# A change to a kernel

A Trainium2 kernel in Tile for eight cores. Each change is traced through the code before it is run; then its result is given, and at the end why.

## The inputs

From the reference program:

~~~python
kernel_name = 'mk_decoder_postln_d1_seqx_r8_7327cc'
~~~

The reference program's inputs, by name, type and shape, before any split over the cores:

~~~text
x: bfloat16 [4, 256, 128]
ctx_1024: bfloat16 [4, 1601, 128]
fside_BxSxS2_0: bfloat16 [4, 256, 1601]
mask_Bx1x1xS2_ff0: bfloat16 [4, 1, 1, 1601]
L0_attn_Wqkv: bfloat16 [384, 128]
L0_attn_Wo: bfloat16 [128, 128]
L0_xattn_Wq: bfloat16 [4, 128, 16, 64]
L0_xattn_Wk: bfloat16 [4, 128, 16, 64]
L0_xattn_Wv: bfloat16 [4, 128, 16, 64]
L0_xattn_Wo: bfloat16 [4, 16, 64, 128]
L0_xattn_Wth: bfloat16 [4, 1, 32]
L0_xattn_bth: bfloat16 [4, 32]
L0_xattn_Wto: bfloat16 [4, 32, 1]
L0_xattn_bto: bfloat16 [4, 1]
L0_xattn_Wf1: bfloat16 [4, 128, 512]
L0_xattn_bf1: bfloat16 [4, 512]
L0_xattn_Wf2: bfloat16 [4, 512, 128]
L0_xattn_bf2: bfloat16 [4, 128]
L0_ffn_Wg: bfloat16 [8, 128]
L0_ffn_W1: bfloat16 [8, 256, 128]
L0_ffn_W2: bfloat16 [8, 128, 256]
L0_ffn_W3: bfloat16 [8, 256, 128]
~~~

## The kernel

This version passes the check below. Lines that stand in the diff are not repeated here, as marked.

~~~python
# ... lines 1 to 5 stand in the diff
from concourse.kernels.custom_comms.mesh import tile_mesh_allgather_device, tile_mesh_alltoall_device
BF = mybir.dt.bfloat16
F16 = mybir.dt.float16
F32 = mybir.dt.float32
U16 = mybir.dt.uint16
# ... lines 11 to 29 stand in the diff
    pos = np.arange(256, dtype=np.float32)
    freqs = np.exp(-math.log(10000.0) * np.arange(0, dh, 2, dtype=np.float32) / dh)
    ang = np.repeat(pos[:, None] * freqs[None, :], 2, axis=-1)
    rope = np.zeros((2, 128, 2, 128), np.float32)
    for h in range(2):
        a = ang[h * 128:(h + 1) * 128].T
        rope[h, :, 0, :] = np.tile(np.cos(a), (16, 1))
        rope[h, :, 1, :] = np.tile(np.sin(a), (16, 1))
    cm = np.zeros((2, 128, 2, 128), np.float32)
    for h in range(2):
        for kt in range(2):
            k = kt * 128 + np.arange(128)[:, None]
            q = h * 128 + np.arange(128)[None, :]
            cm[h, :, kt, :] = (k <= q)
# ... lines 44 to 50 stand in the diff
    rope_np, cm_np, hm_np = _tables()
    rope_d = nc.inline_tensor(rope_np, name="rope_tab")
    cm_d = nc.inline_tensor(cm_np, name="causal_tab")
    hm_d = nc.inline_tensor(hm_np, name="head_tab")
    pid = nc.sync.partition_id()
    hsel = nc.sync.snap(pid % 2)
    with tc.sbuf_pool(name="c", bufs=1) as C, tc.sbuf_pool(name="w2", bufs=2) as W2, \
            tc.sbuf_pool(name="wk", bufs=4) as WK, tc.psum_pool(name="ps", bufs=1) as PS:
        def ct(shape, dt, name, tag=None):
            return C.tile(shape, dt, name=name, tag=tag or name)
        def ps_s(shape=(128, 1024), dt=F32):
            return PS.tile(list(shape), dt, name="ps_s", tag="s", bufs=2)
        def ps_m(shape=(128, 512), dt=F32):
            return PS.tile(list(shape), dt, name="ps_m", tag="m", bufs=1)
        x_d = ins["x"]
        xo_b = ct([128, 128], BF, "xo_b")
        xk_b = ct([128, 2, 128], BF, "xk_b")
        wqkv = ct([128, 3, 128], BF, "wqkv")
# ... lines 69 to 86 stand in the diff
        nc.sync.dma_start(out=cmask[:], in_=cm_d[bass.ds(hsel, 1)].rearrange("o p c f -> p (o c) f"))
        nc.sync.dma_start(out=rope_k[:], in_=rope_d[:, :, :, :].rearrange("h p c f -> p h c f"))
        nc.sync.dma_start(out=hmask[:], in_=hm_d[:, :])
        nc.sync.dma_start(out=wo_n[:], in_=ins["L0_attn_Wo"][:, :])
        nc.sync.dma_start(out=ctxn[:, 0:12, :], in_=ins["ctx_1024"][0, 0:1536, :].rearrange("(t p) d -> p t d", p=128))
        nc.sync.dma_start(out=ctxn[0:65, 12, :], in_=ins["ctx_1024"][0, 1536:T2, :])
        mk = ins["mask_Bx1x1xS2_ff0"][0, 0, 0, :]
# ... lines 94 to 119 stand in the diff
        P.affine_select(out=idf[:], in_=idf[:], compare_op=ALU.not_equal, fill=1.0, base=0,
                        pattern=[[-1, 128]], channel_multiplier=1)
        idb = ct([128, 128], BF, "idb")
        V.tensor_copy(idb[:], idf[:])
        onesf = ct([128, 128], F32, "onesf")
        V.memset(onesf[:], 1.0)
        onesb = ct([128, 128], BF, "onesb")
        V.memset(onesb[:], 1.0)
        half = ct([128, 2], F32, "half")
        V.memset(half[:, 0:1], 0.5)
        V.memset(half[:, 1:2], -0.5)
        m32 = ct([128, 32], F32, "m32")
        V.tensor_add(m32[:], idf[:, 0:32], idf[:, 32:64])
        V.tensor_add(m32[:], m32[:], idf[:, 64:96])
        V.tensor_add(m32[:], m32[:], idf[:, 96:128])
        tags = ct([128, 32], U16, "tags")
        for r in range(4):
            for e in range(4):
                V.memset(tags[32 * r:32 * r + 32, 8 * e:8 * e + 8], (4 * (3 - e) + r) * 0x1111)
        w_ = par[:, 0, :]
        b_ = par[:, 1, :]
        o_ = par[:, 2, :]
        absw = ct([128, 128], F32, "absw")
        V.tensor_scalar(absw[:], w_, -1.0, None, ALU.mult)
        V.tensor_tensor(absw[:], absw[:], w_, ALU.max)
        V.tensor_scalar(absw[:], absw[:], 1e-30, None, ALU.max)
        sB = ct([128, 128], F32, "sB")
        V.tensor_scalar(sB[:], w_, 0.0, 2.0, ALU.is_ge, ALU.mult)
        V.tensor_scalar(sB[:], sB[:], -1.0, None, ALU.add)
        stB = ct([128, 128], F32, "stB")
# ... lines 150 to 155 stand in the diff
        gv = gB[:].rearrange("p (a r) -> p r a", r=4)
        for r in range(4):
            P.tensor_copy(G[32 * r:32 * r + 32, :], gv[32 * r:32 * r + 32, r, :])
        def hinge_weights(l):
            hw = W2.tile([128, 8, 128], F16, name=f"hw{l}", tag="hw")
            P.tensor_tensor(
                hw[:].rearrange("p a (q c) -> p a q c", c=32),
                m32[:].unsqueeze(1).unsqueeze(1).to_broadcast([128, 8, 4, 32]),
                G[:, 8 * l:8 * l + 8].unsqueeze(2).unsqueeze(3).to_broadcast([128, 8, 4, 32]), ALU.mult)
            return hw
        rmx = ct([128, 800], BF, "rmx", "g5")
        rmn = ct([128, 800], BF, "rmn")
        for (r_, op) in ((rmx, ALU.max), (rmn, ALU.min)):
            V.tensor_tensor(r_[:], dist[:, 0:800], dist[:, 800:1600], op)
            V.tensor_tensor(r_[:, 0:400], r_[:, 0:400], r_[:, 400:800], op)
            V.tensor_tensor(r_[:, 0:200], r_[:, 0:200], r_[:, 200:400], op)
            V.tensor_tensor(r_[:, 0:1], r_[:, 0:1], dist[:, 1600:1601], op)
        rg = ct([128, 2], F32, "rg")
        V.tensor_reduce(rg[:, 0:1], rmx[:, 0:200], AX.X, ALU.max)
        V.tensor_reduce(rg[:, 1:2], rmn[:, 0:200], AX.X, ALU.min, negate=True)
        D = ct([128, NT, 128], F16, "D")
        V.memset(D[:, 12, :], 0.0)
        pd = ps_s((128, 16, 128), BF)
        for t in range(NT):
            T.transpose(pd[0:TL[t], t, :], dist[:, 128 * t:128 * t + TL[t]], idb[:])
# ... lines 181 to 189 stand in the diff
        T.transpose(pt[:, 4, :], xk_b[:, 0, :], idb[:])
        T.transpose(pt[:, 5, :], xk_b[:, 1, :], idb[:])
        T.transpose(pt[:, 6, :], wo_n[:], idb[:])
        S.copy(wqT[:], pt[:, 0:3, :])
        S.copy(xT[:], pt[:, 3:6, :])
        woT = ct([128, 128], BF, "woT")
        S.copy(woT[:], pt[:, 6, :])
        wrT = ct([128, 2, 64, 2], BF, "wrT")
        wv2 = wqT[:, 0:2, :].rearrange("p a (c two) -> p a c two", two=2)
# ... lines 199 to 206 stand in the diff
        T.matmul(pk[:, 0, :], wqT[:, 1, :], xkT, start=True, stop=True)
        T.matmul(pk[:, 1, :], wr[:, 1, :], xkT, start=True, stop=True)
        T.matmul(pq[:, 2, :], xT[:, 1, :], wqT[:, 2, :], start=True, stop=True)
        T.matmul(pq[:, 3, :], xT[:, 2, :], wqT[:, 2, :], start=True, stop=True)
        qa = ct([128, 2, 128], F32, "qa")
        V.tensor_tensor(qa[:], pq[:, 0:2, :], rope_q[:], ALU.mult)
# ... lines 213 to 219 stand in the diff
        ve = ct([128, 2, 16, 9], BF, "ve")
# ... lines 221 to 236 stand in the diff
                for h in range(8):
                    hh = 8 * hf + h
                    T.matmul(po[:, hh, :], p2[:, h, :], ve[:, kt, hh, :],
                             start=(kt == 0 and hh == 0), stop=(kt == 1), skip_group_check=True)
        rsa = ct([128, 16], F32, "rsa")
        V.reciprocal(rsa[:], po[:, :, 8])
# ... lines 243 to 253 stand in the diff
        V.tensor_tensor(xr[:], py[:], xo_b[:], ALU.add)
        def stats(src):
            st = WK.tile([128, 6], F32, name="st", tag="st")
            V.bn_stats(st[:], src)
            mv = WK.tile([128, 2], F32, name="mv", tag="mv")
            V.bn_aggr(mv[:], st[:])
            return mv
        def layernorm(dst, src):
            mv = stats(src)
            ve_ = WK.tile([128, 1], F32, name="ve_", tag="ve_")
            V.tensor_scalar(ve_[:], mv[:, 1:2], 1e-5, None, ALU.add)
            rs = WK.tile([128, 1], F32, name="rs", tag="rs")
            P.tensor_tensor(rs[:], ve_[:], half[:, 1:2], ALU.pow)
            V.tensor_scalar(dst, src, mv[:, 0:1], rs[:], ALU.subtract, ALU.mult)
        def norm(dst, src):
            mv = stats(src)
            sd = WK.tile([128, 1], F32, name="sd", tag="sd")
            P.tensor_tensor(sd[:], mv[:, 1:2], half[:, 0:1], ALU.pow)
            rs = WK.tile([128, 1], F32, name="rs", tag="rs")
            V.tensor_scalar(rs[:], sd[:], 1e-6, None, ALU.add)
# ... lines 274 to 286 stand in the diff
        V.tensor_scalar(cand[:, 2:3], pr2[:, 1:2], -1.0, None, ALU.mult)
        s4 = ct([128, 32], F32, "s4")
        st4 = ct([128, 32], F32, "st4")
        g4 = ct([128, 32], F32, "g4")
        for l in range(L):
            a = slice(32 * l, 32 * l + 32)
            P.tensor_copy(s4[a, :], sB[a, a])
            P.tensor_copy(st4[a, :], stB[a, a])
            P.tensor_copy(g4[a, :], gB[a, a])
        kn = ct([128, 32], F32, "kn")
        V.tensor_tensor(kn[:], s4[:], st4[:], ALU.mult)
        V.tensor_tensor(kn[:], kn[:], m32[:], ALU.mult)
        V.tensor_reduce(cand[:, 0:1], kn[:], AX.X, ALU.add)
        V.tensor_scalar(cand[:, 0:1], cand[:, 0:1], cand[:, 1:2], cand[:, 2:3], ALU.min, ALU.max)
        fc = ct([128, 3, 32], F32, "fc")
        for i in range(3):
            V.scalar_tensor_tensor(fc[:, i, :], s4[:], cand[:, i:i + 1], st4[:], ALU.mult, ALU.max)
        V.tensor_tensor(fc[:], fc[:], g4[:].unsqueeze(1).to_broadcast([128, 3, 32]), ALU.mult)
        f3 = ct([128, 3], F32, "f3")
# ... lines 306 to 319 stand in the diff
            T.transpose(pc[:, t, 0:TL[t]], ctxn[0:TL[t], t, :], idb[0:TL[t], 0:TL[t]])
        S.copy(ctxT[:, 0:1024], pc[:, 0:8, :].rearrange("p a b -> p (a b)"))
# ... lines 322 to 457 stand in the diff
        x2 = ct([128, 128], F32, "x2")
        layernorm(x2[:], xn[:])
# ... lines 460 to 477 stand in the diff
        m = ps_m((128, 2, 128), BF)
        T.transpose(m[:, 0, :], hl[:, 0, :], idb[:])
        T.transpose(m[:, 1, :], hl[:, 1, :], idb[:])
        x2T = ct([128, 256], BF, "x2T")
        V.tensor_copy(x2T[:], m[:].rearrange("p a b -> p (a b)"))
        xall = ct([128, 8, 256], BF, "xall", "g3")
        tile_mesh_allgather_device(tc, xall[:], x2T[:], "R p c -> S p R c", replica_groups=GROUPS)
        ye = ps_s((128, 8, 128))
        for g in range(4):
            h1 = PS.tile([128, 4, 128], F32, name="h1", tag="a0")
            h3 = PS.tile([128, 4, 128], F32, name="h3", tag="a1")
            for c in range(4):
                T.matmul(h1[:, c, :], w1T[:, 4 * g + c, :], x2T[:, 0:128], start=True, stop=True)
            for c in range(4):
                T.matmul(h3[:, c, :], w3T[:, 4 * g + c, :], x2T[:, 0:128], start=True, stop=True)
            th = Hf[:, 16384 + 4096 * g:16384 + 4096 * g + 1024].bitcast(F32).rearrange("p (a b) -> p a b", b=128)
            S.activation(th, h1[:], AF.Tanh, scale=0.5)
            u = Hf[:, 17408 + 4096 * g:17408 + 4096 * g + 1024].bitcast(F32).rearrange("p (a b) -> p a b", b=128)
            V.scalar_tensor_tensor(u, th, 1.0, h1[:], ALU.add, ALU.mult)
            v = Hf[:, 18432 + 4096 * g:18432 + 4096 * g + 512].rearrange("p (a b) -> p a b", b=128)
            V.tensor_tensor(v, u, h3[:], ALU.mult)
            for e in range(2):
                for c in range(2):
                    ee = 2 * g + e
                    T.matmul(ye[:, ee, :], v[:, 2 * e + c, :], w2T[:, 2 * ee + c, :],
                             start=(c == 0 and ee % 4 == 0), stop=(c == 1), skip_group_check=True)
        wgB = ct([128, 128], BF, "wgB")
        V.tensor_copy(wgB[:], wg[:].to_broadcast([128, 128]))
        sb = ps_s()
        for c in range(2):
            for i in range(2):
                T.matmul(sb[:, 512 * c:512 * c + 512], wgB[:], xall[:, 4 * c:4 * c + 4, 128 * i:128 * i + 128],
                         start=(i == 0), stop=(i == 1))
        pcx = ps_m((128, 8))
        for r in range(8):
            for i in range(2):
                T.matmul(pcx[:, r:r + 1], xall[:, r, 128 * i:128 * i + 128], wg[:],
                         start=(r == 0 and i == 0), stop=(i == 1), skip_group_check=True)
        sc = ct([128, 8], F32, "sc")
        V.tensor_copy(sc[:], pcx[:])
        gm = ct([128, 1], F32, "gm")
        V.tensor_reduce(gm[:], sb[:], AX.X, ALU.max, negate=True)
        cnt = ct([128, 8], F32, "cnt")
        junk = hv(6, 1024)[:, 0, :]
        for r in range(8):
            V.tensor_scalar(junk, sb[:], sc[:, r:r + 1], 0.0, ALU.is_gt, ALU.add, accum_out=cnt[:, r:r + 1])
        ew = ct([128, 8], F32, "ew")
        S.activation(ew[:], sc[:], AF.Exp, bias=gm[:])
        V.scalar_tensor_tensor(ew[:], cnt[:], 127.5, ew[:], ALU.is_lt, ALU.mult)
        es = ct([128, 1], F32, "es")
        V.tensor_reduce(es[:], ew[:], AX.X, ALU.add)
        pes = ps_m((128, 1))
        T.matmul(pes[:], onesf[:], es[:], start=True, stop=True)
        rs = ct([128, 1], F32, "rsw")
        V.reciprocal(rs[:], pes[:])
        V.tensor_scalar(ew[:], ew[:], rs[:], 0.5, ALU.mult, ALU.mult)
        wt = ct([128, 8, 1], F32, "wt")
        tile_mesh_alltoall_device(tc, wt[:], ew[:].unsqueeze(2), replica_groups=GROUPS)
        xf = ct([128, 128], F32, "xf")
        V.tensor_copy(xf[:], x2[:])
        for e in range(8):
            V.scalar_tensor_tensor(xf[:], ye[:, e, :], wt[:, e, :], xf[:], ALU.mult, ALU.add)
        ob_ = ct([128, 128], BF, "ob_")
        layernorm(ob_[:], xf[:])
        oall = ct([128, 8, 128], BF, "oall", "g1")
        tile_mesh_allgather_device(tc, oall[:], ob_[:], "R p c -> S p R c", replica_groups=GROUPS)
        nc.sync.dma_start(out=outs[0][:, :, :].rearrange("b (h p) d -> p (b h) d", p=128), in_=oall[:])
~~~

## The check

Each version is built for the chip and then run in the instruction-level simulator with its race detector on. The run must end, and the outputs must be finite and agree with the reference within bounds. A version can fail by a data race, a semaphore race, a deadlock, NaN or inf, wrong values, a read of memory that it has not written, or a refusal by the build. The simulator fills memory that was never written with NaN and refuses most reads of bytes that still belong to an earlier tile. Tile gives a tile its slot at its first write; tiles of one tag take their slots in the order in which the code first writes them, while other ready work may be reordered; a deadlock over slots is found when the kernel is built. The race detector takes semaphore waits and drains, with what follows from them, as order. Queue order serves between TensorE's matmuls and transposes, except in the row-tile case below; on another engine it does not order a compute instruction's write after an earlier compute instruction's read, whatever the distance. It also counts as data races, when nothing orders them, two engines on one PSUM bank and 32-partition quadrant, reads included; two matmuls from different row tiles of one tiling mode into one bank and quadrant; and two Pool instructions in which different Q7 cores both read or both write the same 16 partitions, the cores being counted from each operand's start partition. A wait on an engine's compute instruction covers its earlier compute instructions. Most reads of SBUF or PSUM bytes last written under another tensor's name are refused, padding included.

## Change 1, to the kernel above

~~~diff
--- before.py
+++ after.py
@@ -1,5 +1,6 @@
 import math
 import numpy as np
+import ml_dtypes
 import concourse.bass as bass
 import concourse.tile as tile
 from concourse import mybir
@@ -11,19 +12,31 @@
 AF = mybir.ActivationFunctionType
 ALU = mybir.AluOpType
 AX = mybir.AxisListType
+EN = mybir.EngineType
 GROUPS = [list(range(8))]
 L = 4
 NT = 13
 T2 = 1601
 TL = [128] * 12 + [65]
 BA = ("core_a", "core_b")
+ALL = ("core_a", "core_b", "hbm")
+NACT0 = 7
+NPOOL0 = 3
+NACT = 2
 def input_shard_spec():
     return {
         "x": (BA, None, None),
         "ctx_1024": (BA, None, None),
         "fside_BxSxS2_0": (BA, "hbm", None),
         "mask_Bx1x1xS2_ff0": (BA, None, None, None),
-        "L0_ffn_Wg": (("core_a", "core_b", "hbm"), None),
+        "L0_ffn_Wg": (ALL, None),
+        "L0_xattn_Wq": (None, None, ALL, None),
+        "L0_xattn_Wk": (None, None, ALL, None),
+        "L0_xattn_Wv": (None, None, ALL, None),
+        "L0_xattn_Wo": (None, ALL, None, None),
+        "L0_ffn_W1": (ALL, None, None),
+        "L0_ffn_W2": (ALL, None, None),
+        "L0_ffn_W3": (ALL, None, None),
     }
 def _tables():
     dh = 8
@@ -44,7 +57,7 @@
     hm = np.zeros((128, 16), np.float32)
     for h in range(16):
         hm[h * 8:(h + 1) * 8, h] = 1.0
-    return rope, cm, hm
+    return rope, cm.astype(ml_dtypes.bfloat16), hm.astype(ml_dtypes.bfloat16)
 def kernel(tc, ins, outs):
     nc = tc.nc
     V, S, P, T = nc.vector, nc.scalar, nc.gpsimd, nc.tensor
@@ -69,18 +82,23 @@
         wo_n = ct([128, 128], BF, "wo_n")
         rope_k = ct([128, 2, 2, 128], F32, "rope_k")
         rope_q = ct([128, 2, 128], F32, "rope_q")
-        cmask = ct([128, 2, 128], F32, "cmask")
-        hmask = ct([128, 16], F32, "hmask")
+        cmask = ct([128, 2, 128], BF, "cmask")
+        hmask = ct([128, 16], BF, "hmask")
         dist = ct([128, T2], BF, "dist", "g2")
         par = ct([128, 3, 128], BF, "par")
         ctxn = ct([128, NT, 128], BF, "ctxn", "g3")
         maskr = ct([16, 128], BF, "maskr")
-        nc.sync.dma_start(out=xk_b[:], in_=x_d[0].rearrange("(t p) d -> p t d", p=128))
+        wown = [WK.tile([128, L, 128], BF, name=f"wown{i}", tag="p", bufs=7) for i in range(4)]
+        eown = WK.tile([128, 6, 128], BF, name="eown", tag="p", bufs=7)
         nc.sync.dma_start(out=dist[:], in_=ins["fside_BxSxS2_0"][0])
         for i, nm in enumerate(("L0_xattn_Wth", "L0_xattn_bth", "L0_xattn_Wto")):
             a = ins[nm]
             a = a[:, :].flatten() if len(a.shape) == 2 else a[:, :, :].flatten()
             nc.sync.dma_start(out=par[:, i, :], in_=a.partition_broadcast(128))
+        for i, nm in enumerate(("Wq", "Wk", "Wv")):
+            nc.sync.dma_start(out=wown[i][:], in_=ins["L0_xattn_" + nm][:, :, :, :].rearrange("l d n h -> d l (n h)"))
+        nc.sync.dma_start(out=wown[3][:], in_=ins["L0_xattn_Wo"][:, :, :, :].rearrange("l n h d -> (n h) l d"))
+        nc.sync.dma_start(out=xk_b[:], in_=x_d[0].rearrange("(t p) d -> p t d", p=128))
         nc.sync.dma_start(out=wqkv[:], in_=ins["L0_attn_Wqkv"][:, :].rearrange("(t p) d -> p t d", p=128))
         nc.sync.dma_start(out=xo_b[:], in_=x_d[0, bass.ds(hsel * 128, 128), :])
         nc.sync.dma_start(out=rope_q[:], in_=rope_d[bass.ds(hsel, 1)].rearrange("o p c f -> p (o c) f"))
@@ -94,26 +112,19 @@
         P.memset(maskr[:], -1e30)
         nc.sync.dma_start(out=maskr[0:12, :], in_=mk[0:1536].rearrange("(t p) -> t p", p=128))
         nc.sync.dma_start(out=maskr[12:13, 0:65], in_=mk[1536:T2].unsqueeze(0))
-        wq_t, wk_t, wv_t, wox_t, wf1_t, wf2_t, bf1_t, bf2_t = [[None] * L for _ in range(8)]
+        nc.sync.dma_start(out=eown[:, 0:2, :], in_=ins["L0_ffn_W1"][0].rearrange("(k p) c -> p k c", p=128))
+        nc.sync.dma_start(out=eown[:, 2:4, :], in_=ins["L0_ffn_W3"][0].rearrange("(k p) c -> p k c", p=128))
+        nc.sync.dma_start(out=eown[:, 4:6, :], in_=ins["L0_ffn_W2"][0].rearrange("c (k h) -> c k h", k=2))
+        wf1_t, wf2_t, bf1_t, bf2_t = [[None] * L for _ in range(4)]
         def load_layer(l):
-            wk_t[l] = W2.tile([128, 1024], BF, name=f"wk{l}", tag="wk", bufs=1)
-            nc.sync.dma_start(out=wk_t[l][:], in_=ins["L0_xattn_Wk"][l].rearrange("d n h -> d (n h)"))
-            wq_t[l] = W2.tile([128, 1024], BF, name=f"wq{l}", tag="wq")
-            nc.sync.dma_start(out=wq_t[l][:], in_=ins["L0_xattn_Wq"][l].rearrange("d n h -> d (n h)"))
-            wv_t[l] = W2.tile([128, 1024], BF, name=f"wv{l}", tag="wv")
-            nc.sync.dma_start(out=wv_t[l][:], in_=ins["L0_xattn_Wv"][l].rearrange("d n h -> d (n h)"))
-            wox_t[l] = W2.tile([128, 8, 128], BF, name=f"wo{l}", tag="wo")
-            nc.sync.dma_start(out=wox_t[l][:], in_=ins["L0_xattn_Wo"][l].rearrange("(a b) h d -> (b h) a d", b=2))
             wf1_t[l] = W2.tile([128, 512], BF, name=f"wf1{l}", tag="wf1")
             nc.sync.dma_start(out=wf1_t[l][:], in_=ins["L0_xattn_Wf1"][l])
             wf2_t[l] = W2.tile([128, 4, 128], BF, name=f"wf2{l}", tag="wf2")
             nc.sync.dma_start(out=wf2_t[l][:], in_=ins["L0_xattn_Wf2"][l].rearrange("(c p) d -> p c d", p=128))
-            bf1_t[l] = W2.tile([128, 512], BF, name=f"bf1{l}", tag="bf1")
-            bf2_t[l] = W2.tile([128, 128], BF, name=f"bf2{l}", tag="bf2")
-            P.memset(bf1_t[l][:], 0.0)
-            P.memset(bf2_t[l][:], 0.0)
-            nc.sync.dma_start(out=bf1_t[l][0:1], in_=ins["L0_xattn_bf1"][l].unsqueeze(0))
-            nc.sync.dma_start(out=bf2_t[l][0:1], in_=ins["L0_xattn_bf2"][l].unsqueeze(0))
+            bf1_t[l] = W2.tile([1, 512], BF, name=f"bf1{l}", tag="bf1")
+            bf2_t[l] = W2.tile([1, 128], BF, name=f"bf2{l}", tag="bf2")
+            nc.sync.dma_start(out=bf1_t[l][:], in_=ins["L0_xattn_bf1"][l].unsqueeze(0))
+            nc.sync.dma_start(out=bf2_t[l][:], in_=ins["L0_xattn_bf2"][l].unsqueeze(0))
         load_layer(0)
         idf = ct([128, 128], F32, "idf")
         P.memset(idf[:], 0.0)
@@ -150,6 +161,8 @@
         V.reciprocal(stB[:], absw[:])
         V.scalar_tensor_tensor(stB[:], stB[:], -1.0, b_, ALU.mult, ALU.mult)
         V.tensor_scalar(stB[:], stB[:], 60000.0, -60000.0, ALU.min, ALU.max)
+        nstB = ct([128, 128], F32, "nstB")
+        V.tensor_scalar(nstB[:], stB[:], -1.0, None, ALU.mult)
         gB = ct([128, 128], F32, "gB")
         V.tensor_tensor(gB[:], absw[:], o_, ALU.mult)
         G = ct([128, 32], F32, "G")
@@ -181,9 +194,52 @@
         V.tensor_copy(D[:, 0:8, :], pd[:, 0:8, :])
         S.copy(D[:, 8:12, :], pd[:, 8:12, :])
         S.copy(D[0:65, 12, :], pd[0:65, 12, :])
+        pw = ps_s((128, 16, 128), BF)
+        for l in range(L):
+            for i in range(3):
+                T.transpose(pw[:, 3 * l + i, :], wown[i][:, l, :], idb[:])
+        wTs = [WK.tile([128, 6, 128], BF, name=f"wT{i}", tag="p", bufs=7) for i in range(2)]
+        S.copy(wTs[0][:, 0:3, :], pw[:, 0:3, :])
+        S.copy(wTs[0][:, 3:6, :], pw[:, 3:6, :])
+        S.copy(wTs[1][:], pw[:, 6:12, :])
+        def fold(l, dst, ps):
+            wT, l3 = wTs[l // 2], 3 * (l % 2)
+            for i in range(2):
+                for j in range(2):
+                    a = slice(64 * j, 64 * j + 64)
+                    if i == 0:
+                        T.matmul(ps[:, j, :], wT[a, l3, :], wT[a, l3 + 1, :], start=True, stop=True)
+                    else:
+                        T.matmul(ps[:, 2 + j, :], wT[a, l3 + 2, :], wown[3][a, l, :], start=True, stop=True)
+        AM = {0: W2.tile([128, 8, 4, 128], BF, name="AM0", tag="AM")}
+        mine0 = ct([128, 4, 128], BF, "mine0")
+        pf = ps_s((128, 8, 128))
+        fold(0, mine0, pf)
+        S.mul(mine0[:, 0:2, :], pf[:, 0:2, :], 0.125)
+        S.copy(mine0[:, 2:4, :], pf[:, 2:4, :])
+        tile_mesh_allgather_device(tc, AM[0][:].rearrange("p r j d -> p r (j d)"), mine0[:].rearrange("p j d -> p (j d)"),
+                                   "R p c -> S p R c", replica_groups=GROUPS)
+        mine1 = ct([128, 18, 128], BF, "mine1", "mine1")
+        for (l, o) in ((1, 0), (2, 0), (3, 0)):
+            pf = ps_s((128, 8, 128))
+            fold(l, None, pf)
+            S.mul(mine1[:, 4 * l - 4:4 * l - 2, :], pf[:, 0:2, :], 0.125)
+            S.copy(mine1[:, 4 * l - 2:4 * l, :], pf[:, 2:4, :])
+        pe = ps_s((128, 16, 128), BF)
+        for i in range(6):
+            T.transpose(pe[:, i, :], eown[:, i, :], idb[:])
+        S.copy(mine1[:, 12:18, :], pe[:, 0:6, :])
+        min_d = nc.dram_tensor("own_weights", [128, 18 * 128], BF)
+        all_d = nc.dram_tensor("all_weights", [8, 128, 18 * 128], BF)
+        nc.sync.dma_start(out=min_d[:, :], in_=mine1[:].rearrange("p a b -> p (a b)"))
+        tile_mesh_allgather_device(tc, all_d[:, :, :], min_d[:, :], replica_groups=GROUPS)
+        def load_am(l):
+            AM[l] = W2.tile([128, 8, 4, 128], BF, name=f"AM{l}", tag="AM")
+            nc.sync.dma_start(out=AM[l][:].rearrange("p r j d -> p r (j d)"),
+                              in_=all_d[:, :, 512 * l - 512:512 * l].rearrange("r p c -> p r c"))
         wqT = ct([128, 3, 128], BF, "wqT")
         xT = ct([128, 3, 128], BF, "xT")
-        pt = PS.tile([128, 8, 128], BF, name="pt", tag="a0")
+        pt = ps_s((128, 16, 128), BF)
         for i in range(3):
             T.transpose(pt[:, i, :], wqkv[:, i, :], idb[:])
         T.transpose(pt[:, 3, :], xo_b[:], idb[:])
@@ -199,8 +255,9 @@
         P.tensor_scalar(wrT[:, :, :, 0], wv2[:, :, :, 1], -1.0, None, ALU.mult)
         P.tensor_copy(wrT[:, :, :, 1], wv2[:, :, :, 0])
         wr = wrT[:].rearrange("p a c two -> p a (c two)")
-        pq = PS.tile([128, 4, 128], F32, name="pq", tag="a1")
-        pk = PS.tile([128, 2, 256], F32, name="pk", tag="a2")
+        pqk = ps_s((128, 8, 128))
+        pq = pqk[:, 0:4, :]
+        pk = pqk[:, 4:8, :].rearrange("p (c a) b -> p c (a b)", c=2)
         T.matmul(pq[:, 0, :], wqT[:, 0, :], xT[:, 0, :], start=True, stop=True)
         T.matmul(pq[:, 1, :], wr[:, 0, :], xT[:, 0, :], start=True, stop=True)
         xkT = xT[:, 1:3, :].rearrange("p a b -> p (a b)")
@@ -213,7 +270,7 @@
         qT = ct([128, 128], BF, "qT")
         V.tensor_tensor(qT[:], qa[:, 0, :], qa[:, 1, :], ALU.add)
         ka = ct([128, 2, 2, 128], F32, "ka", "g5")
-        V.tensor_tensor(ka[:], pk[:].rearrange("p c (h f) -> p c h f", h=2),
+        V.tensor_tensor(ka[:], pk.rearrange("p c (h f) -> p c h f", h=2),
                         rope_k[:].rearrange("p h c f -> p c h f"), ALU.mult)
         kT = ct([128, 2, 128], BF, "kT")
         V.tensor_tensor(kT[:], ka[:, 0], ka[:, 1], ALU.add)
@@ -221,16 +278,18 @@
         V.memset(ve[:, :, :, 8:9], 1.0)
         S.copy(ve[:, :, :, 0:8], pq[:, 2:4, :].rearrange("p t (h c) -> p t h c", c=8))
         qm = ct([128, 16, 128], BF, "qm", "g1")
-        V.tensor_tensor(qm[:], qT[:].unsqueeze(1).to_broadcast([128, 16, 128]),
-                        hmask[:].unsqueeze(2).to_broadcast([128, 16, 128]), ALU.mult)
-        po = PS.tile([128, 16, 9], F32, name="po", tag="a0")
+        for hf in range(2):
+            a = slice(8 * hf, 8 * hf + 8)
+            V.tensor_tensor(qm[:, a, :], qT[:].unsqueeze(1).to_broadcast([128, 8, 128]),
+                            hmask[:, a].unsqueeze(2).to_broadcast([128, 8, 128]), ALU.mult)
+        po = PS.tile([128, 16, 9], F32, name="po", tag="a2")
         for kt in range(2):
             for hf in range(2):
                 s = ps_s()
                 for j in range(2):
                     T.matmul(s[:, 512 * j:512 * j + 512], kT[:, kt, :],
                              qm[:, 8 * hf + 4 * j:8 * hf + 4 * j + 4, :], start=True, stop=True)
-                p = WK.tile([128, 8, 128], BF, name="p", tag="p", bufs=5)
+                p = WK.tile([128, 8, 128], BF, name="p", tag="p", bufs=7)
                 S.activation(p[:].rearrange("p a b -> p (a b)"), s[:], AF.Exp, scale=1.0 / math.sqrt(8.0))
                 p2 = p
                 V.tensor_tensor(p2[:], p[:], cmask[:, kt, :].unsqueeze(1).to_broadcast([128, 8, 128]), ALU.mult)
@@ -243,11 +302,11 @@
         oa = ct([128, 128], BF, "oa")
         V.tensor_tensor(oa[:].rearrange("p (h c) -> p h c", c=8), po[:, :, 0:8],
                         rsa[:].unsqueeze(2).to_broadcast([128, 16, 8]), ALU.mult)
-        ptm = PS.tile([128, 128], BF, name="ptm", tag="a1")
+        ptm = ps_s((128, 128), BF)
         T.transpose(ptm[:], oa[:], idb[:])
         oaT = ct([128, 128], BF, "oaT")
         S.copy(oaT[:], ptm[:])
-        py = PS.tile([128, 128], F32, name="py", tag="a2")
+        py = ps_s((128, 128))
         T.matmul(py[:], oaT[:], woT[:], start=True, stop=True)
         x1 = ct([128, 128], F32, "x1")
         xr = ct([128, 128], F32, "xr")
@@ -274,13 +333,13 @@
             V.reciprocal(rs[:], rs[:])
             V.tensor_scalar(dst, src, mv[:, 0:1], rs[:], ALU.subtract, ALU.mult)
         layernorm(x1[:], xr[:])
-        pr = ps_m((2, 128))
+        pr = ps_s((2, 128))
         T.transpose(pr[:], rg[:], idf[:])
         r1 = ct([2, 1], F32, "r1")
         V.tensor_reduce(r1[:], pr[:], AX.X, ALU.max)
         r2 = ct([2, 2], F32, "r2")
         V.tensor_scalar(r2[:], idf[0:2, 0:2], r1[:], None, ALU.mult)
-        pr2 = ps_m((128, 2))
+        pr2 = ps_s((128, 2))
         T.matmul(pr2[:], onesf[0:2, :], r2[:], start=True, stop=True)
         cand = ct([128, 3], F32, "cand")
         V.tensor_copy(cand[:, 1:2], pr2[:, 0:1])
@@ -306,14 +365,19 @@
         V.tensor_reduce(f3[:], fc[:], AX.X, ALU.add)
         f1 = ct([128, 1], F32, "f1")
         V.tensor_reduce(f1[:], f3[:], AX.X, ALU.max)
-        pr3 = ps_m((1, 128))
+        pr3 = ps_s((1, 128))
         T.transpose(pr3[:], f1[:], idf[:])
         m1 = ct([1, 4], F32, "m1")
         V.tensor_reduce(m1[:], pr3[:].rearrange("p (l k) -> p l k", l=4), AX.X, ALU.max, negate=True)
-        pr4 = ps_m((128, 4))
+        pr4 = ps_s((128, 4))
         T.matmul(pr4[:], onesf[0:1, :], m1[:], start=True, stop=True)
         negm = ct([128, 4], F32, "negm")
-        V.tensor_copy(negm[:], pr4[:])
+        gs = ct([128, 128], F32, "gs")
+        V.tensor_tensor(gs[:], gB[:], stB[:], ALU.mult)
+        corr = ct([128, 4], F32, "corr")
+        V.tensor_reduce(corr[:, 0:1], gs[:, 0:NACT0], AX.X, ALU.add)
+        V.tensor_reduce(corr[:, 1:4], gs[:].rearrange("p (l k) -> p l k", k=32)[:, 1:4, 0:NACT], AX.X, ALU.add)
+        V.tensor_tensor(negm[:], pr4[:], corr[:], ALU.add)
         ctxT = ct([128, NT * 128], BF, "ctxT")
         pc = ps_s((128, 16, 128), BF)
         for t in range(NT):
@@ -322,136 +386,210 @@
         S.copy(ctxT[:, 1024:T2], pc[:].rearrange("p a b -> p (a b)")[:, 1024:T2])
         mrow = ct([16, 1], F32, "mrow")
         V.tensor_reduce(mrow[:], maskr[:], AX.X, ALU.max)
-        pm1 = ps_m((1, 16))
+        pm1 = ps_s((1, 16))
         T.transpose(pm1[:], mrow[:], idf[0:16, 0:16])
         mm1 = ct([1, 1], F32, "mm1")
         V.tensor_reduce(mm1[:], pm1[:], AX.X, ALU.max, negate=True)
-        pm2 = ps_m((128, 1))
+        pm2 = ps_s((128, 1))
         T.matmul(pm2[:], onesf[0:1, :], mm1[:], start=True, stop=True)
         nmx = ct([128, 1], F32, "nmx")
         V.tensor_copy(nmx[:], pm2[:])
-        pm3 = ps_m((128, 16), BF)
+        pm3 = ps_s((128, 16), BF)
         T.transpose(pm3[:], maskr[:], idb[0:16, 0:16])
         wmask = ct([128, 16], F32, "wmask")
         S.activation(wmask[:], pm3[:], AF.Exp, bias=nmx[:])
         ctxe = ct([128, NT, 129], BF, "ctxe")
         V.tensor_copy(ctxe[:, :, 128], wmask[:, 0:NT])
         for t in range(NT):
-            V.tensor_scalar(ctxe[0:TL[t], t, 0:128], ctxn[0:TL[t], t, :], wmask[0:TL[t], t:t + 1], None, ALU.mult)
+            P.tensor_scalar(ctxe[0:TL[t], t, 0:128], ctxn[0:TL[t], t, :], wmask[0:TL[t], t:t + 1], None, ALU.mult)
         H = ct([128, 32, NT * 128], F16, "H")
         Df = D[:].rearrange("p a b -> p (a b)")
-        def hinges(l, split):
-            for k in range(32):
-                c = 32 * l + k
-                V.tensor_scalar(H[:, k, :], Df, sB[:, c:c + 1], stB[:, c:c + 1], ALU.mult, ALU.max)
-        def bias(l):
-            E = W2.tile([128, NT, 128], BF, name=f"E{l}", tag="E")
-            hw = hinge_weights(l)
-            for q in range(4):
-                lo = 512 * q
-                n = 512 if q < 3 else 128
-                m = ps_m()
-                for a in range(8):
-                    T.matmul_sparse(m[:, 0:n], hw[:, a, :], tags[:], H[:, 4 * a:4 * a + 4, lo:lo + n],
-                                    start=(a == 0), stop=(a == 7))
-                S.activation(E[:].rearrange("p a b -> p (a b)")[:, lo:lo + n], m[:, 0:n], AF.Exp, bias=negm[:, l:l + 1])
-            return E
-        qmx = ct([128, 16, 128], BF, "qmx")
-        V.memset(qmx[0:64, 8:16, :], 0.0)
-        V.memset(qmx[64:128, 0:8, :], 0.0)
-        def kT_weights(l):
-            wkT = W2.tile([128, 8, 128], BF, name=f"wkT{l}", tag="wkT")
-            m = ps_m((128, 8, 128), BF)
-            for a in range(8):
-                T.transpose(m[:, a, :], wk_t[l][:, 128 * a:128 * a + 128], idb[:])
-            S.copy(wkT[:], m[:])
-            return wkT
+        def hinge(l, k, eng):
+            c = 32 * l + k
+            if eng is S:
+                S.activation(H[:, k, :], Df, AF.Relu, bias=nstB[:, c:c + 1], scale=sB[:, c:c + 1])
+            else:
+                eng.tensor_scalar(H[:, k, :], Df, sB[:, c:c + 1], stB[:, c:c + 1], ALU.mult, ALU.max)
+        class Bias:
+            LO = (0, 512, 1024, 1536)
+            TAG = ("m", "a0", "a1", "a2")
+            def __init__(self, l, order):
+                self.l, self.order, self.i = l, order, 0
+                self.bank, self.left, self.ready = {}, [8] * 4, []
+                self.hw = hinge_weights(l)
+                self.E = W2.tile([128, NT, 128], BF, name=f"E{l}", tag="E", bufs=1)
+            def fill(self, n):
+                while n > 0 and self.i < len(self.order):
+                    c, a = self.order[self.i]
+                    self.i += 1
+                    n -= 1
+                    lo = self.LO[c]
+                    w = 512 if c < 3 else 128
+                    first = c not in self.bank
+                    if first:
+                        self.bank[c] = PS.tile([128, 512], F32, name=f"bias{c}", tag=self.TAG[c])
+                    self.left[c] -= 1
+                    T.matmul_sparse(self.bank[c][:, 0:w], self.hw[:, a, :], tags[:], H[:, 4 * a:4 * a + 4, lo:lo + w],
+                                    start=first, stop=(self.left[c] == 0))
+                    if self.left[c] == 0:
+                        self.ready.append(c)
+            def exps(self):
+                for c in self.ready:
+                    lo = self.LO[c]
+                    w = 512 if c < 3 else 128
+                    S.activation(self.E[:].rearrange("p a b -> p (a b)")[:, lo:lo + w], self.bank[c][:, 0:w], AF.Exp,
+                                 bias=negm[:, self.l:self.l + 1])
+                self.ready = []
+        class NoBias:
+            def fill(self, n):
+                pass
+            def exps(self):
+                pass
         x = ct([128, 128], F32, "x")
-        V.tensor_copy(x[:], x1[:])
-        def xhatT(src, name):
+        def xhatT(src, name, B, n):
             xh = WK.tile([128, 128], BF, name=name, tag="xh")
             norm(xh[:], src)
+            B.fill(n)
             m = ps_s((128, 128), BF)
             T.transpose(m[:], xh[:], idb[:])
             r = WK.tile([128, 128], BF, name=name + "T", tag="xhT")
             V.tensor_copy(r[:], m[:])
             return r
-        hinges(0, None)
-        E = bias(0)
-        for l in range(L):
-            if l + 1 < L:
-                load_layer(l + 1)
-            wkT = kT_weights(l)
-            xT_ = xhatT(x[:], "xa")
-            pqx = ps_s((128, 8, 128))
-            for a in range(8):
-                T.matmul(pqx[:, a, :], wq_t[l][:, 128 * a:128 * a + 128], xT_[:], start=True, stop=True)
-            V.tensor_scalar(qmx[0:64, 0:8, :], pqx[0:64], 0.125, None, ALU.mult)
-            S.mul(qmx[64:128, 8:16, :], pqx[64:128], 0.125)
+        def queries(l, xT_):
             qt = ct([128, 16, 128], BF, "qt", "g1")
             for hf in range(2):
                 pqt = ps_s((128, 8, 128))
                 for a in range(8):
-                    T.matmul(pqt[:, a, :], wkT[:, a, :], qmx[:, 8 * hf + a, :], start=True, stop=True)
+                    n = 8 * hf + a
+                    T.matmul(pqt[:, a, :], AM[l][:, n // 2, n % 2, :], xT_[:], start=True, stop=True)
                 V.tensor_copy(qt[:, 8 * hf:8 * hf + 4, :], pqt[:, 0:4, :])
                 S.copy(qt[:, 8 * hf + 4:8 * hf + 8, :], pqt[:, 4:8, :])
-            z = ct([128, 8, 128], BF, "z", "g2")
-            for hf in range(2):
-                acc = [PS.tile([128, 3, 129], F32, name=f"acc{i}", tag=f"a{i}") for i in range(3)]
-                for t in range(NT):
-                    tl = TL[t]
-                    s = ps_s()
-                    for j in range(2):
-                        T.matmul(s[0:tl, 512 * j:512 * j + 512], ctxT[:, 128 * t:128 * t + tl],
-                                 qt[:, 8 * hf + 4 * j:8 * hf + 4 * j + 4, :], start=True, stop=True)
-                    p = WK.tile([128, 8, 128], BF, name="p", tag="p", bufs=5)
-                    S.activation(p[0:tl].rearrange("p a b -> p (a b)"), s[0:tl, :], AF.Exp)
-                    p2 = p
-                    eng = P if (t % 2 == 1) else V
-                    eng.tensor_tensor(p2[0:tl], p[0:tl], E[0:tl, t, :].unsqueeze(1).to_broadcast([tl, 8, 128]), ALU.mult)
+            return qt
+        def evac(acc, ob):
+            for i in range(3):
+                n = 3 if i < 2 else 2
+                rd = WK.tile([128, 3], F32, name="rd", tag="rd")
+                V.reciprocal(rd[:, 0:n], acc[i][:, 0:n, 128])
+                V.tensor_tensor(ob[:, 3 * i:3 * i + n, :], acc[i][:, 0:n, 0:128],
+                                rd[:, 0:n].unsqueeze(2).to_broadcast([128, n, 128]), ALU.mult)
+        def project(l, hf, oT, py):
+            for h in range(8):
+                n = 8 * hf + h
+                T.matmul(py, oT[:, h, :], AM[l][:, n // 2, 2 + n % 2, :], start=(h == 0), stop=(h == 7))
+        def attention(l, qt, E):
+            ps, acc, st = {}, {}, {}
+            def front(u):
+                hf, t = divmod(u, NT)
+                tl = TL[t]
+                s = ps_s()
+                for j in range(2):
+                    T.matmul(s[0:tl, 512 * j:512 * j + 512], ctxT[:, 128 * t:128 * t + tl],
+                             qt[:, 8 * hf + 4 * j:8 * hf + 4 * j + 4, :], start=True, stop=True)
+                p = WK.tile([128, 8, 128], BF, name="p", tag="p", bufs=7)
+                S.activation(p[0:tl].rearrange("p a b -> p (a b)"), s[0:tl, :], AF.Exp)
+                eng = P if (u % 2 == 1 and u < 24) else V
+                eng.tensor_tensor(p[0:tl], p[0:tl], E[0:tl, t, :].unsqueeze(1).to_broadcast([tl, 8, 128]), ALU.mult)
+                ps[u] = p
+            def back(u):
+                hf, t = divmod(u, NT)
+                tl = TL[t]
+                if t == 0:
+                    acc[hf] = [PS.tile([128, 3, 129], F32, name=f"acc{i}", tag=f"a{i}") for i in range(3)]
+                for h in range(8):
+                    T.matmul(acc[hf][h // 3][:, h % 3, :], ps[u][0:tl, h, :], ctxe[0:tl, t, :],
+                             start=(t == 0 and h % 3 == 0), stop=(t == NT - 1), skip_group_check=True)
+                del ps[u]
+            more = l + 1 < L
+            todo = [k for k in range(NACT, 32)] if more else []
+            for u in range(2 * NT):
+                front(u)
+                if u <= 16:
+                    if u >= 4:
+                        back(u - 4)
+                elif u >= 18:
+                    back(u - 5)
+                if u == 16:
+                    ob = WK.tile([128, 8, 128], BF, name="ob", tag="ob", bufs=1)
+                    evac(acc[0], ob)
+                if u == 19:
+                    m = ps_m((128, 8, 128), BF)
                     for h in range(8):
-                        T.matmul(acc[h // 3][:, h % 3, :], p2[0:tl, h, :], ctxe[0:tl, t, :],
-                                 start=(t == 0 and h % 3 == 0), stop=(t == NT - 1), skip_group_check=True)
+                        T.transpose(m[:, h, :], ob[:, h, :], idb[:])
+                    oT = WK.tile([128, 8, 128], BF, name="oT", tag="oT", bufs=1)
+                    V.tensor_copy(oT[:, 0:4, :], m[:, 0:4, :])
+                    S.copy(oT[:, 4:8, :], m[:, 4:8, :])
+                if u == 21:
+                    py = ps_m((128, 128))
+                    project(l, 0, oT, py[:])
+                    V.tensor_tensor(x[:], x[:], py[:], ALU.add)
+                if more and u in (1, 11):
+                    hinge(l + 1, 0 if u == 1 else 1, S)
+                n = 0 if u == 16 else (2 if u in (2, 5, 8, 11, 22) else 1)
+                for _ in range(n):
+                    if todo:
+                        hinge(l + 1, todo.pop(0), V)
+            while todo:
+                hinge(l + 1, todo.pop(0), V)
+            for u in range(21, 26):
+                back(u)
+            return acc[1]
+        for k in range(32):
+            e = S if k < NACT0 else (P if k < NACT0 + NPOOL0 else V)
+            hinge(0, k, e)
+        order = [(c, a) for c in (0, 1, 2) for a in range(8)]
+        order = [(c, a) for a in (2, 3, 4, 5, 6, 7, 0, 1) for c in (0, 1, 2)] + [(3, a) for a in range(8)]
+        B = Bias(0, order)
+        B.fill(32)
+        B.exps()
+        V.tensor_copy(x[:], x1[:])
+        load_am(1)
+        qt = queries(0, xhatT(x[:], "xa", NoBias(), 0))
+        order = [(c, a) for c in (0, 1) for a in range(7)] + [(0, 7), (1, 7)] + [(c, a) for c in (2, 3) for a in range(8)]
+        with tc.manual_schedule(engines={EN.PE, EN.DVE, EN.Activation, EN.Pool}):
+            for l in range(L):
+                if l + 1 < L:
+                    load_layer(l + 1)
+                if l in (1, 2):
+                    load_am(l + 1)
+                acc = attention(l, qt, B.E)
+                B = Bias(l + 1, order) if l + 1 < L else NoBias()
                 ob = WK.tile([128, 8, 128], BF, name="ob", tag="ob", bufs=1)
-                for i in range(3):
-                    n = 3 if i < 2 else 2
-                    rd = WK.tile([128, 3], F32, name="rd", tag="rd")
-                    V.reciprocal(rd[:, 0:n], acc[i][:, 0:n, 128])
-                    V.tensor_tensor(ob[:, 3 * i:3 * i + n, :], acc[i][:, 0:n, 0:128],
-                                    rd[:, 0:n].unsqueeze(2).to_broadcast([128, n, 128]), ALU.mult)
-                m = ps_m((128, 8, 128), BF)
+                B.fill(4)
+                evac(acc, ob)
+                m = ps_s((128, 8, 128), BF)
                 for h in range(8):
                     T.transpose(m[:, h, :], ob[:, h, :], idb[:])
                 oT = WK.tile([128, 8, 128], BF, name="oT", tag="oT", bufs=1)
                 V.tensor_copy(oT[:, 0:4, :], m[:, 0:4, :])
                 S.copy(oT[:, 4:8, :], m[:, 4:8, :])
-                pz = ps_s((128, 8, 128))
-                for h in range(8):
-                    T.matmul(pz[:, h, :], wv_t[l][:, 128 * h:128 * h + 128], oT[:, h, :], start=True, stop=True)
-                r = slice(64 * hf, 64 * hf + 64)
-                V.tensor_copy(z[r, 0:4, :], pz[r, 0:4, :])
-                S.copy(z[r, 4:8, :], pz[r, 4:8, :])
-            py = ps_s((128, 128))
-            for a in range(8):
-                T.matmul(py[:], z[:, a, :], wox_t[l][:, a, :], start=(a == 0), stop=(a == 7))
-            V.tensor_tensor(x[:], x[:], py[:], ALU.add)
-            xT_ = xhatT(x[:], "xf")
-            ph = ps_s((128, 4, 128))
-            for c in range(4):
-                T.matmul(ph[:, c, :], bf1_t[l][:, 128 * c:128 * c + 128], onesb[:], start=(c == 0), stop=False, skip_group_check=True)
-            for c in range(4):
-                T.matmul(ph[:, c, :], wf1_t[l][:, 128 * c:128 * c + 128], xT_[:], start=False, stop=True, skip_group_check=True)
-            hs = WK.tile([128, 4, 128], BF, name="hs", tag="hs", bufs=1)
-            V.tensor_scalar(hs[:, 0:2, :], ph[:, 0:2, :], 0.0, None, ALU.max)
-            S.activation(hs[:, 2:4, :], ph[:, 2:4, :], AF.Relu)
-            py = ps_s((128, 128))
-            T.matmul(py[:], onesb[:], bf2_t[l][:], start=True, stop=False)
-            for c in range(4):
-                T.matmul(py[:], hs[:, c, :], wf2_t[l][:, c, :], start=False, stop=(c == 3))
-            V.tensor_tensor(x[:], x[:], py[:], ALU.add)
-            if l + 1 < L:
-                hinges(l + 1, None)
-                E = bias(l + 1)
+                B.fill(3)
+                py = ps_s((128, 128))
+                project(l, 1, oT, py[:])
+                V.tensor_tensor(x[:], x[:], py[:], ALU.add)
+                ph = ps_s((128, 4, 128))
+                for c in range(4):
+                    T.matmul(ph[:, c, :], bf1_t[l][:, 128 * c:128 * c + 128], onesb[0:1, :], start=(c == 0), stop=False,
+                             skip_group_check=True)
+                xT_ = xhatT(x[:], "xf", B, 8)
+                B.fill(1)
+                for c in range(4):
+                    T.matmul(ph[:, c, :], wf1_t[l][:, 128 * c:128 * c + 128], xT_[:], start=False, stop=True, skip_group_check=True)
+                hs = WK.tile([128, 4, 128], BF, name="hs", tag="hs", bufs=1)
+                V.tensor_scalar(hs[:, 0:2, :], ph[:, 0:2, :], 0.0, None, ALU.max)
+                S.activation(hs[:, 2:4, :], ph[:, 2:4, :], AF.Relu)
+                B.exps()
+                B.fill(1)
+                py = ps_s((128, 128))
+                T.matmul(py[:], onesb[0:1, :], bf2_t[l][:], start=True, stop=False)
+                for c in range(4):
+                    T.matmul(py[:], hs[:, c, :], wf2_t[l][:, c, :], start=False, stop=(c == 3))
+                V.tensor_tensor(x[:], x[:], py[:], ALU.add)
+                if l + 1 < L:
+                    xT_ = xhatT(x[:], "xa", B, 8)
+                    B.exps()
+                    B.fill(32)
+                    qt = queries(l + 1, xT_)
+                    B.exps()
         xn = ct([128, 128], F32, "xn")
         norm(xn[:], x[:])
         V.tensor_tensor(xn[:], xn[:], x1[:], ALU.add)
@@ -460,18 +598,12 @@
         Hf = H[:].rearrange("p a b -> p (a b)").bitcast(BF)
         def hv(i, inner):
             return Hf[:, 2048 * i:2048 * i + 2048].rearrange("p (a b) -> p a b", b=inner)
-        w1n, w3n, w2n, w1T, w3T, w2T = hv(0, 128), hv(1, 128), hv(2, 256), hv(3, 128), hv(4, 128), hv(5, 128)
-        nc.sync.dma_start(out=w1n, in_=ins["L0_ffn_W1"][:, :, :].rearrange("e (k p) c -> p (e k) c", p=128))
-        nc.sync.dma_start(out=w3n, in_=ins["L0_ffn_W3"][:, :, :].rearrange("e (k p) c -> p (e k) c", p=128))
-        nc.sync.dma_start(out=w2n, in_=ins["L0_ffn_W2"][:, :, :].rearrange("e c h -> c e h"))
         wg = ct([128, 1], BF, "wg")
         nc.sync.dma_start(out=wg[:], in_=ins["L0_ffn_Wg"][0, :].unsqueeze(1))
-        for (src, dst) in ((w1n, w1T), (w3n, w3T), (w2n.rearrange("p e (k h) -> p (e k) h", k=2), w2T)):
-            for hlf in range(2):
-                m = ps_m((128, 8, 128), BF)
-                for a in range(8):
-                    T.transpose(m[:, a, :], src[:, 8 * hlf + a, :], idb[:])
-                S.copy(dst[:, 8 * hlf:8 * hlf + 8, :], m[:])
+        w1T, w3T, w2T = hv(3, 128), hv(4, 128), hv(5, 128)
+        for i, w_ in enumerate((w1T, w3T, w2T)):
+            nc.sync.dma_start(out=w_.rearrange("p (r k) c -> p r (k c)", k=2),
+                              in_=all_d[:, :, 1536 + 256 * i:1792 + 256 * i].rearrange("r p c -> p r c"))
         hl = ct([128, 2, 128], BF, "hl")
         V.tensor_copy(hl[:, 0, :], x2[:])
         V.tensor_tensor(hl[:, 1, :], x2[:], hl[:, 0, :], ALU.subtract)
~~~

### Trace

**Step 1. Hunks in order.**
- Import and constants: `ml_dtypes`, `EN`, `ALL`, `NACT0`, `NPOOL0`, `NACT`. The shard spec gives each core two heads and one expert.
- Tables: `cm` and `hm` become bf16, and so do `cmask` and `hmask`.
- Loads: `wown[0..3]` and `eown` go in tag "p" (7 slots). `xk_b` moves. `bf1`/`bf2` become one-partition tiles.
- `nstB` is new. `pw`, `wTs`, `fold`, `mine0`, `mine1`, `pe`, `own_weights`, `all_weights`, `AM` and two allgathers appear, with PSUM in tag "s".
- `pt`, `pq`/`pk`, `ptm`, `py`, `pr*` and `pm*` move to tag "s", and `po` moves to "a2".
- `negm` gains `corr`, and `gs` is new. The `ctxe` scaling moves to Pool.
- The hinges, the bias class on "m","a0","a1","a2", queries through `AM`, and the `front`/`back` pipeline are rewritten under a manual schedule.
- Expert weights are loaded from `all_d` into `H`.

**Step 2. SBUF space.** Does it still fit? The printed C tiles, rounded up to 32 bytes:
- Loads through `maskr`: 13760.
- `idf` through `D`, with `nstB`: 11456, giving 25216.
- `mine0` 1024 and `mine1` 4608: 30848.
- - `wqT` through `corr`: 12032, giving 42880.
- `ctxT` 3328, small tiles 160, `ctxe` 3360: 49728.
- `H` 106496: 156224.
- `x` and the tail tiles 3840: 160064.

W2 holds wf1, wf2 and bf1 at 2048 each, bf2 512, hw 4096, E 3328 and AM 16384, which is 30464. WK holds p 14336, xh and xhT 2048, ob and oT 4096, hs 1024 and six small tags 768, which is 22272. The total is 212800 against 224 − 16 KiB, about 208 KiB. It barely fits, so far as the printed tiles show.

**Step 3. PSUM space.** Tag "s" has two slots of 4096 bytes, four banks. "m" takes one and "a0".."a2" take three. That makes eight banks.

**Step 4. Tag "p" at the start.** Four `wown`, one `eown` and two `wTs` fill exactly seven slots. `wown[0]` is released after the `pw` transposes, and the rest after the folds and the `pe` transposes. The first attention `p` comes later in write order. No cycle closes.

**Step 5. The transposes into `pw`.** `pw` is `(128, 16, 128)` bf16, and indices 0..11 each have 256 bytes. Index 7 ends at 2048, so none crosses a bank. The operands are full 128-row ones. `S.copy(wTs[0][:, 0:3, :], ...)` writes the layer 0 part and `3:6` the layer 1 part. `wTs[1]` takes `pw[:, 6:12, :]`. In `fold(l)`, `l3 = 3 * (l % 2)` picks 0 or 3, which matches.

**Step 6. The values of `fold`.** `wT[a, l3, :]` is Wq transposed, with head dimension on the partitions, and `wT[a, l3 + 1, :]` is Wk transposed. The product is Wq·Wkᵀ, which queries uses as the stationary operand. The second form is Wv·Wo for the head. With `a = 64*j..64*j+64` each head is one half of the partitions. The 0.125 scale sits on the query part. The algebra holds.

**Step 7. Where the `fold` matmuls run and land.** Are two row tiles writing one bank? For l=0 and `pf = ps_s((128, 8, 128))`, F32, one index is 512 bytes, so indices 0..3 are bytes 0..2047, a single bank.
- i=0, j=0: operands on partitions 0:64, row tile 0, output `ps[:, 0, :]`, bytes 0..511.
- i=0, j=1: operands on partitions 64:128, row tile 64, output `ps[:, 1, :]`, bytes 512..1023.
- i=1, j=0: partitions 0:64, output `ps[:, 2, :]`, bytes 1024..1535.
- i=1, j=1: partitions 64:128, output `ps[:, 3, :]`, bytes 1536..2047.

All have K=64 and M=128, so the tiling mode is the same, the row tiles alternate, and all four quadrants of one bank are written each time. The Trainium skill's page "PSUM — Partial Sum Buffer" says different row tiles may not access one bank together, and that software must synchronise them. It records error 1004 at four or more columns per matmul. Does anything separate them? The four are adjacent on TensorE, read the same ready tiles `wTs[0]` and `wown[3]`, and have no instruction of another engine between them. Only queue order connects them, and the check excepts row tiles from that. Disjoint columns do not help, because the rule is by bank and quadrant. The suspicion stands. Layers 1, 2 and 3 repeat it with their own `pf`.

**Step 8. Was this geometry already present?** The printed older matmuls use K=128, or `onesf[0:2]` and `onesf[0:1]`, which start at partition 0. The old `qmx` path padded heads with zeros to K=128. The half-partition operands starting at 64 are new here.

**Step 9. Biases with one partition.** `bf1_t[l]` against `onesb[0:1, :]` opens `ph` with row tile 0 of a 32-row mode, and the `wf1` matmuls are K=128. That is a different mode from the same start row, not two row tiles of one mode. The accumulation starts on c=0 only, in one bank, and the other columns find clear bits. This is fine.

**Step 10. Attention slots.** u=0..3 hold up to four `p`. From u=4 to 16 the lag is four. At u=17 no `back` runs, leaving 13..17. From u=18 the lag is five, with at most six live, under seven. `acc[1]` is first written at `back(13)`, u=18, after `evac(acc[0], ob)` at u=16. `ps_m` at u=19 and u=21 follows the previous "m" use. No slot cycle appears.

**Step 11. Bias banks.** After attention, `B.fill(4)` and `B.fill(3)` cover (0,0)..(0,6) in "m", whose last reader was the u=21 add. Chunk 1 in "a0" opens after `evac(acc, ob)`. `exps` empties "m" before the next u=19. E has one buffer, and its first new write follows the last `front` of the layer.

**Step 12. Gathers and late loads.** `all_d` is written by the allgather before `load_am` reads it, as DRAM accesses with names that Tile can order. The columns `512*l-512` for l=1..3 end at 1536, and the experts take 1536..2304 = 18·128. The indices agree. The helper's body is not printed.

**Step 13. Weighing.** Space is tight but fits on the printed lines, and no deadlock is visible. The `fold` conflict occurs on every schedule, since its neighbours are unseparated except by queue order, and it comes early in the run. The forecast is that the build succeeds and the race detector reports two matmuls of different row tiles in the bank of `pf`.

Verdict before the run: it fails with a data race (chance of passing: 6 in 100).

### Result

The version failed with a data race.

~~~text
concourse.bass_interp.WorkerRaceCondition: Worker process crashed during simulation: 1 (exit code 1), 2 (exit code 1), 3 (exit code 1), 4 (exit code 1), 5 (exit code 1), 6 (exit code 1), 7 (exit code 1), 8 (exit code 1)
Worker 1 raised bass_rust.PsumBankConflict: PSUM bank conflict (core 0): PE WRITE(ps_s_264) and the earlier PE WRITE(ps_s_264) both use PSUM bank 0, partitions 0-31, and nothing orders them: the earlier instruction is PE instruction #52 and engine PE is only synchronized with PE instructions through #50. PSUM collision: two Tensor Engine matmuls from different row tiles (stationary operands at SBUF partitions 0 and 64, tiling mode 64x128) write the same PSUM bank quadrant (partitions 0-127 and 0-127) without ordering. The PE array runs different row tiles of one tiling mode concurrently; on tr [cut]
Prior Instruction I-265 :  PE Matmult out=[dt.float32@ps_s_264_set:[[1024, 128], [1, 128]]] in=[dt.bfloat16@wT0_257_set+128:[[768, 64], [1, 128]], dt.bfloat16@wT0_257_set:[[768, 64], [1, 128]]] start_tensor_calc=True stop_tensor_calc=True tile_size=(64, 128) tile_position=(0, 0) ldweights=False  layer=timed_kernel
Current Instruction I-266 :  PE Matmult out=[dt.float32@ps_s_264_set+128:[[1024, 128], [1, 128]]] in=[dt.bfloat16@wT0_257_set+49280:[[768, 64], [1, 128]], dt.bfloat16@wT0_257_set+49152:[[768, 64], [1, 128]]] start_tensor_calc=True stop_tensor_calc=True tile_size=(64, 128) tile_position=(64, 0) ldweights=False  layer=timed_kernel
Prior Instruction Traceback:
File "kernel.py", line 217, in kernel
fold(0, mine0, pf)
File "kernel.py", line 211, in fold
T.matmul(ps[:, j, :], wT[a, l3, :], wT[a, l3 + 1, :], start=True, stop=True)
~~~

## Trying a fix

Step 7 already found this fault. I-265 and I-266 are its first pair, i=0 with j=0 and j=1 of `fold(0, mine0, pf)`: stationary operands at partitions 0 and 64, mode 64x128, both into bank 0 of `ps_s_264`. The message is cut after "on tr". A repair can give each `j` its own bank.

~~~diff
--- before.py
+++ after.py
@@ -209,13 +209,14 @@
                     a = slice(64 * j, 64 * j + 64)
                     if i == 0:
-                        T.matmul(ps[:, j, :], wT[a, l3, :], wT[a, l3 + 1, :], start=True, stop=True)
+                        T.matmul(ps[:, 4 * j, :], wT[a, l3, :], wT[a, l3 + 1, :], start=True, stop=True)
                     else:
-                        T.matmul(ps[:, 2 + j, :], wT[a, l3 + 2, :], wown[3][a, l, :], start=True, stop=True)
+                        T.matmul(ps[:, 4 * j + 1, :], wT[a, l3 + 2, :], wown[3][a, l, :], start=True, stop=True)
         AM = {0: W2.tile([128, 8, 4, 128], BF, name="AM0", tag="AM")}
         mine0 = ct([128, 4, 128], BF, "mine0")
         pf = ps_s((128, 8, 128))
         fold(0, mine0, pf)
-        S.mul(mine0[:, 0:2, :], pf[:, 0:2, :], 0.125)
-        S.copy(mine0[:, 2:4, :], pf[:, 2:4, :])
+        pfv = pf[:].rearrange("p (j i) d -> p i j d", j=2)
+        S.mul(mine0[:, 0:2, :], pfv[:, 0, :, :], 0.125)
+        S.copy(mine0[:, 2:4, :], pfv[:, 1, :, :])
         tile_mesh_allgather_device(tc, AM[0][:].rearrange("p r j d -> p r (j d)"), mine0[:].rearrange("p j d -> p (j d)"),
                                    "R p c -> S p R c", replica_groups=GROUPS)
@@ -224,6 +225,7 @@
             pf = ps_s((128, 8, 128))
             fold(l, None, pf)
-            S.mul(mine1[:, 4 * l - 4:4 * l - 2, :], pf[:, 0:2, :], 0.125)
-            S.copy(mine1[:, 4 * l - 2:4 * l, :], pf[:, 2:4, :])
+            pfv = pf[:].rearrange("p (j i) d -> p i j d", j=2)
+            S.mul(mine1[:, 4 * l - 4:4 * l - 2, :], pfv[:, 0, :, :], 0.125)
+            S.copy(mine1[:, 4 * l - 2:4 * l, :], pfv[:, 1, :, :])
         pe = ps_s((128, 16, 128), BF)
         for i in range(6):
~~~

Head 0 now writes indices 0 and 1, the first bank of `pf`; head 1 writes 4 and 5, the second. All four layers use `fold`, and the views restore the order query, query, value, value. No slot or byte is added. The main risk is a fault hidden by the early stop, above all in the DRAM gather, the Pool work or the manually scheduled attention, none of which the failed run is known to have cleared. Chance of passing: 66 in 100.

The patched version passed the check.

The run confirms that giving each `j` its own bank ends the reported conflict and that no second fault that the check can find was hidden behind it; the patched version was not run on a chip. The patch cures the fault and adds no order. It gives up nothing of the change: the fold results keep their place in `mine0` and `mine1`. The two hunks belong together: the new indices in `fold` need the new views at both evacuations. The printed code shows no other place to mend.

## Why change 1 failed

The deciding rule stands in the check and on the Trainium skill's page "PSUM — Partial Sum Buffer": queue order does not separate different row tiles of one mode in one bank and quadrant. Before the change no printed matmul started its operands above partition 0, and the old `qmx` path padded its heads to K=128, so this rule had nothing to catch.

A chip would be harmed: the PSUM page reports error 1004 measured on trn2 at four or more fp32 columns per matmul.

The trace in hindsight. The forecast was right, and by the true cause. Step 7 decided it, with the bytes, row tiles and missing separation all correct.

Step 8 is false in "The printed older matmuls use K=128, or `onesf[0:2]` and `onesf[0:1]`". The older `p2[0:tl, h, :]` against `ctxe[0:tl, t, :]` has K=65 at t=12. It starts at partition 0, so the finding stands.

Step 4 is false in "`wown[0]` is released after the `pw` transposes, and the rest after the folds and the `pe` transposes". The `pw` transposes are the last readers of `wown[0]`, `wown[1]` and `wown[2]` alike, and of the `wown` tiles only `wown[3]` is read by the folds. The seven slots are still enough, so its conclusion stands.

The sums in step 2 recount to 212800 against about 208 KiB, though step 12 rested on an unprinted helper. The build of this version settles the space and slot-deadlock doubts, and the patched version's pass covers the gathers of step 12 in the simulator. The patched version raises no race over the one-partition biases of step 9; their behaviour on a chip is not run.

To carry over. When a change slices K into partition ranges such as 0:64 and 64:128, compute the PSUM bank of each matmul's output. Row tiles of one mode that share a bank and quadrant need an order beyond TensorE's queue, even at disjoint columns.
